# A change to a kernel

A Trainium2 kernel in Tile. Each change is traced through the code before it is run; then its result is given, and at the end why.

## The inputs

From the reference program:

~~~python
kernel_name = 'mk_macaron_d1_jaxref_r8_2745a8'
_drawn_inputs = setup_inputs
def setup_inputs(seed: int=0):
    np.random.seed(seed)
    _w = jnp.asarray
    def _L0_attn_setup():
        import jax, jax.numpy as jnp
        import numpy as np
        import math
        HIDDEN = 256
        NUM_HEADS = 16
        HEAD_SIZE = HIDDEN // NUM_HEADS
        BATCH = 2
        SEQ = 256
        key = jax.random.key(seed)
        k_x, k_wq, k_bq, k_wo, k_bo = jax.random.split(key, 5)
        scale_in = 1.0 / math.sqrt(HIDDEN)
        return {'x': jax.random.normal(k_x, (BATCH, SEQ, HIDDEN), dtype=jnp.float32), 'Wqkv': jax.random.normal(k_wq, (HIDDEN, 3 * HIDDEN), dtype=jnp.float32) * scale_in, 'bqkv': jax.random.normal(k_bq, (3 * HIDDEN,), dtype=jnp.float32) * 0.01, 'Wo': jax.random.normal(k_wo, (HIDDEN, HIDDEN), dtype=jnp.float32) * scale_in, 'bo': jax.random.normal(k_bo, (HIDDEN,), dtype=jnp.float32) * 0.01}
    _L0_attn_in = _L0_attn_setup()
    def _L0_ffn_setup():
        import jax, jax.numpy as jnp
        import numpy as np
        HIDDEN = 256
        N_EXPERTS = 8
        N_SHARED = 2
        TOP_K = 2
        MOE_FF = 176
        SHARED_FF = N_SHARED * MOE_FF
        SCALE = 2.5
        BATCH, SEQ = (2, 128)
        key = jax.random.key(seed)
        ks = jax.random.split(key, 8)
        s = 0.02
        return {'hidden_states': jax.random.normal(ks[0], (BATCH, SEQ, HIDDEN), jnp.float32), 'gate_w': jax.random.normal(ks[1], (N_EXPERTS, HIDDEN), jnp.float32) * s, 'shared_wg': jax.random.normal(ks[2], (SHARED_FF, HIDDEN), jnp.float32) * s, 'shared_wu': jax.random.normal(ks[3], (SHARED_FF, HIDDEN), jnp.float32) * s, 'shared_wd': jax.random.normal(ks[4], (HIDDEN, SHARED_FF), jnp.float32) * s, 'exp_wg': jax.random.normal(ks[5], (N_EXPERTS, MOE_FF, HIDDEN), jnp.float32) * s, 'exp_wu': jax.random.normal(ks[6], (N_EXPERTS, MOE_FF, HIDDEN), jnp.float32) * s, 'exp_wd': jax.random.normal(ks[7], (N_EXPERTS, HIDDEN, MOE_FF), jnp.float32) * s}
    _L0_ffn_in = _L0_ffn_setup()
    _d = {'L0_attn_x': _L0_attn_in['x'], 'L0_attn_Wqkv': _L0_attn_in['Wqkv'], 'L0_attn_bqkv': _L0_attn_in['bqkv'], 'L0_attn_Wo': _L0_attn_in['Wo'], 'L0_attn_bo': _L0_attn_in['bo'], 'L0_ffn_gate_w': _L0_ffn_in['gate_w'], 'L0_ffn_shared_wg': _L0_ffn_in['shared_wg'], 'L0_ffn_shared_wu': _L0_ffn_in['shared_wu'], 'L0_ffn_shared_wd': _L0_ffn_in['shared_wd'], 'L0_ffn_exp_wg': _L0_ffn_in['exp_wg'], 'L0_ffn_exp_wu': _L0_ffn_in['exp_wu'], 'L0_ffn_exp_wd': _L0_ffn_in['exp_wd']}
    _x0 = _d['L0_attn_x']
    _d['L0_attn_x'] = jax.random.normal(jax.random.fold_in(jax.random.key(seed), 1), (4, 512, 256), dtype=_x0.dtype)
    del _x0
    return _d
def setup_inputs(seed=0):
    import zlib
    import numpy as np
    out = dict(_drawn_inputs(seed))
    spreads = {}
    factors = {'L0_attn_bqkv': 4.878,
     'L0_attn_bo': 5.872,
     'L0_ffn_gate_w': 8.569,
     'L0_ffn_shared_wg': 2.893,
     'L0_ffn_shared_wu': 2.862,
     'L0_ffn_shared_wd': 2.857,
     'L0_ffn_exp_wg': 2.721,
     'L0_ffn_exp_wu': 2.692,
     'L0_ffn_exp_wd': 2.679}
    for name, (base, spread) in spreads.items():
        noise = np.random.default_rng([zlib.crc32(name.encode()), seed]).standard_normal(out[name].shape)
        drawn = base * np.exp(spread * noise) if base else spread * noise
        out[name] = jnp.asarray(drawn.astype(out[name].dtype))
    for name, factor in factors.items():
        out[name] = (out[name] * factor).astype(out[name].dtype)
    return out
~~~

## The kernel

This version passes the check below. Parts that the changes do not touch are left out, as marked.

~~~python
from contextlib import ExitStack
import concourse.bass as bass
import concourse.tile as tile
from concourse import mybir
from concourse.masks import make_causal_mask, make_identity, make_lower_triangular
from concourse._compat import with_exitstack
F32 = mybir.dt.float32
I32 = mybir.dt.int32
U32 = mybir.dt.uint32
PE = mybir.EngineType.PE
SP = mybir.EngineType.SP
AF = mybir.ActivationFunctionType
ALU = mybir.AluOpType
AX = mybir.AxisListType
PSUM = bass.MemoryType.PSUM
DRAM = bass.MemoryType.DRAM
P = 128
B = 4
S = 512
D = 256
NT = S // P
KD = D // P
# ... lines 23 to 25 left out
NH = 2
E = 8
FE = 176
FS = 352
NC = 3
G2 = 2 * FE
FH = FE // 2
T = B * S
# ... lines 34 to 40 stand in the diff
DROP = -1e30
BIG = 3e38
def rows_of(c):
    return min(P, FS - c * P)
@with_exitstack
def macaron(ctx: ExitStack, tc: tile.TileContext, x_in, wqkv_in, bqkv_in, wo_in, bo_in, gate_in,
            swg_in, swu_in, swd_in, egu_in, ewd_in, out):
    nc = tc.nc
    const = ctx.enter_context(tc.tile_pool(name="const", bufs=1))
    work = ctx.enter_context(tc.tile_pool(name="work", bufs=2))
    dram = ctx.enter_context(tc.tile_pool(name="dram", bufs=1, space=DRAM))
    ps = ctx.enter_context(tc.tile_pool(name="ps", bufs=2, space=PSUM))
    ctx.enter_context(tc.manual_schedule())
    def pair_of_banks(name):
        return ps.tile([P, 2, S], F32, tag="pair", name=name)
    def bank(name, tag="single"):
        return ps.tile([P, S], F32, tag=tag, name=name)
    def dense(name):
        return bank(name, "dense")
    xs = [const.tile([P, NT, D], F32, name=f"x{b}") for b in range(B)]
    def load_x(b, eng):
        eng.dma_start(out=xs[b], in_=x_in[b].rearrange("(n p) d -> p n d", p=P))
    gw = const.tile([P, KD, E], F32, name="gw")
    wsg = const.tile([P, KD, FS], F32, name="wsg")
    wsu = const.tile([P, KD, FS], F32, name="wsu")
    wsd = const.tile([P, NC, D], F32, name="wsd")
    wgu = const.tile([P, KD, E * G2], F32, name="wgu")
    wd = const.tile([FH, 2, E * D], F32, name="wd")
    wqkv = const.tile([P, KD, 3 * D], F32, name="wqkv")
    wo = const.tile([P, KD, D], F32, name="wo")
    bv = const.tile([P, D], F32, name="bv")
    bo = const.tile([P, D], F32, name="bo")
    bqk = const.tile([P, 2, NH], F32, name="bqk")
# ... lines 74 to 82 left out
    for lo in (0, E * G2 // 2):
        hi = lo + E * G2 // 2
        nc.sync.dma_start(out=wgu[:, :, lo:hi], in_=egu_in[:, lo:hi].rearrange("(k p) f -> p k f", p=P))
# ... lines 86 to 88 left out
    nc.sync.dma_start(out=bv, in_=bqkv_in[2 * D:3 * D].partition_broadcast(P))
    nc.sync.dma_start(out=bo, in_=bo_in.partition_broadcast(P))
    with nc.allow_non_contiguous_dma(reason="512 biases, once"):
        nc.sync.dma_start(out=bqk, in_=bqkv_in[0:2 * D].rearrange("(s h p) -> p s h", s=2, h=NH))
    ident = const.tile([P, P], F32, name="ident")
    make_identity(nc, ident)
    power = const.tile([P, NT], F32, name="power")
    nc.vector.memset(power, -0.5)
    desc = const.tile([P, NT, E], F32, name="desc")
    for e in range(E):
        nc.vector.memset(desc[:, :, e:e + 1], float(E - e))
    triangle = const.tile([P, S], F32, name="triangle")
    nc.gpsimd.memset(triangle, 0.0)
    make_causal_mask(nc, triangle[:, S - P:S], mask_val=DROP)
    later = const.tile([P, P], F32, name="later")
    make_lower_triangular(nc, later, val=1.0, diag=False)
    ones = const.tile([P, P], F32, name="ones")
    nc.gpsimd.memset(ones, 1.0)
    nfloor = const.tile([P, NT], F32, name="nfloor")
    nc.gpsimd.memset(nfloor, -MASKED)
    nc.gpsimd.affine_select(
        out=nfloor, in_=nfloor, compare_op=ALU.not_equal, fill=BIG,
        base=-(S - 1), pattern=[[P, NT]], channel_multiplier=1,
    )
    def numbers(pool, name, pattern, base=0, channel=0):
        t = pool.tile([P] + [n for _, n in pattern], F32, name=name)
        nc.gpsimd.iota(t, pattern=pattern, base=base, channel_multiplier=channel,
                       allow_small_or_imprecise_dtypes=True)
# ... lines 117 to 124 stand in the diff
    nc.gpsimd.iota(blank[:, D:D + 1], pattern=[[0, 1]], base=T, channel_multiplier=1,
                   allow_small_or_imprecise_dtypes=True)
    nc.gpsimd.memset(blank[:, D + 1:D + 2], -1.0)
    ticked = const.tile([1, 1], F32, name="ticked")
# ... lines 129 to 138 stand in the diff
    extra = const.tile([P, 2], F32, name="extra")
    qscale = const.tile([P, 2], F32, name="qscale")
    qbias = const.tile([P, 2, NH], F32, name="qbias")
    kbias = const.tile([P, 2, NH], F32, name="kbias")
    def blanks():
        nc.gpsimd.memset(va, 0.0)
        nc.gpsimd.memset(va[:, :, :, 0:1], 1.0)
        for v in range(2):
            nc.gpsimd.memset(spread[v], 0.0)
    def constants():
        blocks = ident.rearrange("p (r c) -> p r c", c=32)
        for v in range(2):
            nc.vector.tensor_reduce(own[:, v:v + 1], blocks[:, :, 16 * v:16 * v + 16], AX.XY, ALU.add)
            at0 = 16 * (1 - v)
            nc.vector.tensor_reduce(extra[:, v:v + 1], blocks[:, :, at0:at0 + 1], AX.XY, ALU.add)
        nc.vector.tensor_scalar(qscale, extra, -0.25, 0.25, ALU.mult, ALU.add)
        for v in range(2):
            nc.vector.tensor_scalar(qbias[:, v], bqk[:, 0], qscale[:, v:v + 1], None, ALU.mult)
            nc.vector.tensor_scalar(
                kbias[:, v], bqk[:, 1], own[:, v:v + 1], extra[:, v:v + 1], ALU.mult, ALU.add
            )
    stats, roots, shifts, normed = {}, {}, {}, {}
    def measure(b, tiles=range(NT)):
        if tiles[0] == 0:
            stats[b] = work.tile([P, NT, 2], F32, tag="mv", name="mv", bufs=4)
        for t in tiles:
            st = work.tile([P, 6], F32, tag="st", name="st", bufs=4)
            nc.vector.bn_stats(st, xs[b][:, t, :])
            nc.vector.bn_aggr(stats[b][:, t, :], st)
    def root(b):
        rs = work.tile([P, NT], F32, tag="rs", name="rs", bufs=4)
        nc.gpsimd.tensor_scalar(rs, stats[b][:, :, 1], EPS, None, ALU.add)
        nc.gpsimd.tensor_tensor(rs, rs, power, ALU.pow)
        roots[b] = rs
    def offset(b):
        shift = work.tile([P, NT], F32, tag="nmr", name="nmr", bufs=4)
        nc.vector.scalar_tensor_tensor(shift, stats[b][:, :, 0], -1.0, roots[b], ALU.mult, ALU.mult)
        shifts[b] = shift
    def scale(b, tiles=range(NT), pool=None):
        if tiles[0] == 0:
            normed[b] = (pool or work).tile([P, NT, W], F32, tag="xn", name="xn", bufs=4 if pool else 2)
        for t in tiles:
            nc.scalar.activation(
                normed[b][:, t, 0:D], xs[b][:, t, :], AF.Identity,
                bias=shifts[b][:, t:t + 1], scale=roots[b][:, t:t + 1],
            )
    def transposed(src, k, dst):
        pt = dense("pt")
        for t in range(NT):
# ... lines 188 to 195 stand in the diff
        tc.add_to_no_dep_group(group, ins)
        members.append(ins)
    def tick():
        nc.gpsimd.memset(ticked, 0.0)
    def after(ins, others):
        for o in others:
            tc.add_manual_dep(ins, o.name, SYNC, reason="rows written through indices")
    def small(tag, shape=(P, NT, E)):
        return work.tile(list(shape), F32, tag=tag, name=tag)
    def over(v):
        return v.unsqueeze(2).to_broadcast([P, NT, E])
    def logits(b, half):
        if half == 0:
            tops[b] = {"pl": dense("pl")[:, 0:NT * E].rearrange("p (t e) -> p t e", e=E)}
        pl = tops[b]["pl"]
        for t in (2 * half, 2 * half + 1):
            for k in range(KD):
                nc.tensor.matmul(
                    pl[:, t, :], lhsT=rowsT[b][:, k, t * P:(t + 1) * P], rhs=gw[:, k, :],
                    start=(k == 0), stop=(k == KD - 1),
                )
    def sigmoid(b, i):
        r = tops[b]
        if i == 0:
            r["sc"] = small("r_sc")
            nc.vector.tensor_scalar(r["sc"], r["pl"], -80.0, None, ALU.max)
            nc.scalar.activation(r["sc"], r["sc"], AF.Exp, scale=-1.0)
        else:
            nc.vector.tensor_scalar(r["sc"], r["sc"], 1.0, None, ALU.add)
            nc.vector.reciprocal(r["sc"], r["sc"])
    def top(b, n):
        r = tops[b]
        if n == 0:
            r["best"] = small("r_best", (P, 2, NT))
            r["hot"] = small("r_hot", (P, 2, NT, E))
            src = r["sc"]
        else:
            src = small("r_rest")
            nc.vector.scalar_tensor_tensor(src, r["hot"][:, 0], -4.0, r["sc"], ALU.mult, ALU.add)
        m = r["best"][:, n]
        nc.vector.tensor_reduce(m, src, AX.X, ALU.max)
        eq = small("r_eq")
        nc.vector.tensor_tensor(eq, src, over(m), ALU.is_equal)
        nc.vector.tensor_tensor(eq, eq, desc, ALU.mult)
# ... lines 240 to 264 stand in the diff
        nc.tensor.matmul(pp, lhsT=ones, rhs=cum.rearrange("p t e -> p (t e)"), start=False, stop=True)
        row = small("r_row")
        nc.vector.tensor_tensor(row, pp.rearrange("p (t e) -> p t e", e=E), first_row, ALU.add)
        sel = small("r_sel", (P, 2, NT, E))
        nc.vector.tensor_tensor(sel, r["hot"], row.unsqueeze(1).to_broadcast([P, 2, NT, E]), ALU.mult)
        dest = small("r_dest", (P, 2, NT))
# ... lines 271 to 277 stand in the diff
        rec = small("r_rec", (P, NT))
        nc.vector.reciprocal(rec, den)
        g = work.tile([P, 2, NT], F32, tag="gate", name="gate", bufs=B + 1)
# ... lines 281 to 293 stand in the diff
        return nc.values_load(
# ... lines 295 to 354 stand in the diff
                    nc.tensor.transpose(pt[:, i, k], xb[:, i, k * P:(k + 1) * P], ident)
            xT = fp.tile([P, 2, KD, P], F32, tag="xT", name="xT", bufs=2)
# ... lines 357 to 365 stand in the diff
                to[:, 0:n], second[:, 0:n], float(T), xb[:, 0:n, D], ALU.mult, ALU.add
# ... lines 367 to 376 stand in the diff
                        start=(k == 0), stop=(k == KD - 1),
                    )
            a = fp.tile([P, 2, FE], F32, tag="ab", name="ab", bufs=2)
            nc.scalar.activation(a[:, 0:n], gu[:, 0:n, 0:FE], AF.Silu)
            hb = fp.tile([P, 2, FE], F32, tag="hb", name="hb", bufs=2)
# ... lines 382 to 388 stand in the diff
                    nc.tensor.transpose(pt[:, i, c], hb[:, i, c * FH:(c + 1) * FH], ident)
            hT = fp.tile([FH, 2, 2, P], F32, tag="hT", name="hT", bufs=2)
# ... lines 391 to 400 stand in the diff
                        start=(c == 0), stop=(c == 1),
                    )
            y = fp.tile([P, 2, D], F32, tag="yb", name="yb", bufs=3)
# ... lines 404 to 415 stand in the diff
            if s + AHEAD < N:
                load(s + AHEAD)
# ... lines 418 to 451 stand in the diff
            in_=xs[b][:, 2 * q:2 * q + 2],
        )
    hs, halves, pending, waiting = {}, {}, [], []
    UNITS = NC + 2
    def shared(b, i, silu):
        xnT = rowsT[b]
        if i < NC:
            c, m = i, rows_of(i)
            gs = pair_of_banks("gs")
            for n, w in ((0, wsg), (1, wsu)):
                for k in range(KD):
                    nc.tensor.matmul(
                        gs[:m, n], lhsT=w[:, k, c * P:c * P + m], rhs=xnT[:, k, :],
                        start=(k == 0), stop=(k == KD - 1),
                    )
            def gated():
                h = hs[b, c] = work.tile([P, S], F32, tag="h", name="h", bufs=NC + 1)
# ... lines 469 to 471 left out
                else:
                    nc.scalar.activation(h[:m], gs[:m, 0], AF.Tanh, scale=0.5)
                    nc.vector.scalar_tensor_tensor(h[:m], h[:m], 1.0, gs[:m, 0], ALU.add, ALU.mult)
                nc.vector.tensor_tensor(h[:m], h[:m], gs[:m, 1], ALU.mult)
            return gated
        q = i - NC
        po = dense("po").rearrange("p (i d) -> p i d", d=D)
        for i in range(2):
            t = 2 * q + i
            for c in range(NC):
                m = rows_of(c)
                nc.tensor.matmul(
                    po[:, i, :], lhsT=hs[b, c][:m, t * P:(t + 1) * P], rhs=wsd[:m, c, :],
                    start=(c == 0), stop=(c == NC - 1),
                )
        def added():
            xv = xs[b][:, 2 * q:2 * q + 2, :]
            nc.vector.scalar_tensor_tensor(xv, po, halves[b], xv, ALU.mult, ALU.add)
        return added
    def flush():
        while pending:
            pending.pop(0)()
    def fill(silu=True, lag=1):
        flush()
        pending.append(shared(*waiting.pop(0), silu))
        if not lag:
            flush()
    def wait_with(b):
        waiting.extend((b, i) for i in range(UNITS))
    LEAD = 10
    PER = 2 * NT
    TILES = [0, 3, 2, 1]
    def attention(ap, beside):
        xnTs, qs, ks, mxs, oTs, prs, os = {}, {}, {}, {}, {}, {}, {}
        wes, sums, ats, aTs, avs = {}, {}, {}, {}, {}
        def turn_in(b, k):
            if k == 0:
                xnTs[b] = work.tile([P, KD, S], F32, tag="xnT", name="xnT")
            transposed(normed[b], k, xnTs[b])
        def project(b, half, s):
            xnT = xnTs[b]
            pq = dense("pq")
            for k in range(KD):
                c0 = s * D + half * P
                nc.tensor.matmul(
                    pq, lhsT=wqkv[:, k, c0:c0 + P], rhs=xnT[:, k, :], start=(k == 0), stop=(k == KD - 1)
                )
            name = ("qT", "kT")[s]
            to = ap.tile([P, 2, S], F32, tag=name, name=name, bufs=3)
            for v in range(2):
                if s == 0:
                    nc.vector.tensor_scalar(
                        to[:, v], pq, qscale[:, v:v + 1], qbias[:, v, half:half + 1], ALU.mult, ALU.add
                    )
                else:
                    nc.scalar.activation(
                        to[:, v], pq, AF.Identity, bias=kbias[:, v, half:half + 1], scale=own[:, v:v + 1]
                    )
            (qs, ks)[s][b, half] = to
        def values(b, i):
            xnT = xnTs[b]
# ... lines 533 to 554 left out
        def rows(r):
            return slice(32 * r, 32 * r + 32)
        def max_pair(w, pair):
            b, g, t = w // 16, w // 4 % 4, TILES[w % 4]
            half, v, n = g // 2, g % 2, (t + 1) * P
# ... lines 560 to 587 left out
        def exp_pair(w, pair):
            b, g, c = w // 16, w // 4 % 4, w % 4
            half, v, n = g // 2, g % 2, S - c * P
# ... lines 591 to 605 left out
        def weigh(j, part):
            b, g = j // 4, j % 4
            if part == 0:
                avs[j] = dense("av")
            av = avs[j]
            for c in (2 * part, 2 * part + 1):
                pr = prs.pop(4 * j + c)
                for r in range(4):
                    nc.tensor.matmul(
                        av[rows(r), c * P:S], lhsT=va[:, c, 4 * g + r, :], rhs=pr[:, r],
                        start=(c == 0), stop=(c == NT - 1),
                    )
            if part == 1:
                if g == 0:
                    oTs[b] = ap.tile([P, NG, S], F32, tag="oT", name="oT")
                nc.scalar.copy(oTs[b][:, g, :], av)
# ... lines 622 to 640 left out
                ats[b] = ap.tile([P, NT, D], F32, tag="at", name="at")
# ... lines 642 to 652 left out
        def turn(b, k):
            if k == 0:
                aTs[b] = work.tile([P, KD, S], F32, tag="fT", name="aT")
            transposed(ats[b], k, aTs[b])
        def output(b, i):
            aT = aTs[b]
            py = dense("py").rearrange("p (j d) -> p j d", d=D)
# ... lines 660 to 666 left out
            xv = xs[b][:, 2 * i:2 * i + 2]
            nc.vector.tensor_tensor(xv, xv, py, ALU.add)
        def at_round(s, f, *args):
            beside.setdefault(s, []).append((f, args))
        NW = 16 * B
        for b in range(B):
            r0 = 4 * PER * b
            last = b == B - 1
            if b > 0:
                for s, f, *args in (
# ... lines 677 to 679 left out
                ):
                    at_round(r0 + s, f, b, *args)
            for s, f, *args in (
                (7, behind), (9, bias, 0), (11, bias, 1), (22, masked_weight),
                (24, masked, 0), (26, masked, 1), (28, masked, 2), (30, masked, 3),
            ):
                at_round(r0 + s, f, b, *args)
            if not last:
                for s, f, *args in (
                    (36, normalize, 0), (37, normalize, 1), (38, normalize, 2), (39, normalize, 3),
                    (41, turn, 0), (42, turn, 1), (44, output, 0), (45, output, 1),
                ):
                    at_round(r0 + s, f, b, *args)
        for j in range(4 * B):
            at_round(PER * j + PER - 1 - LEAD, spread_out, j)
            at_round(PER * j - 2, shift, j)
            if j < 4 * B - 1:
                at_round(PER * j + 8, weigh, j, 0)
                at_round(PER * j + 10, weigh, j, 1)
        def run(first, end):
            for s in range(first, end):
# ... lines 701 to 705 left out
                for f, args in beside.get(s, []):
                    f(*args)
        fetch(0, 0)
        fill()
        for t in (0, 1):
            merge(0, 0, t)
            measure(0, (t,))
        for i in range(NT, 2 * NT):
            weighted(0, 0, i)
            joined(0, 0, i)
        fill()
        measure(0, (2, 3))
        root(0)
        fill()
        offset(0)
        scale(0)
        for k in range(KD):
            turn_in(0, k)
        project(0, 0, 0)
        project(0, 0, 1)
        at_round(-9, fill)
        at_round(-7, flush)
        at_round(-7, project, 0, 1, 0)
        at_round(-5, project, 0, 1, 1)
        at_round(-3, values, 0, 0)
        at_round(-1, values, 0, 1)
# ... lines 732 to 753 stand in the diff
        fill()
# ... lines 755 to 763 stand in the diff
        transposed(normed[b], k, rowsT[b])
    def start(fp):
        def turned(b):
            for k in range(KD):
                turn_out(b, k, None if b == B - 1 else fp)
        def scored(b):
            for half in range(2):
                logits(b, half)
        def choose(b):
# ... lines 773 to 785 stand in the diff
        def units(n):
            for _ in range(n):
                fill()
        for b in range(B):
            wait_with(b)
        measure(0)
        root(0)
        measure(1, (0, 1))
        offset(0)
        scale(0, pool=fp)
        measure(1, (2, 3))
        root(1)
        blanks()
        turned(0)
        offset(1)
        scale(1, pool=fp)
# ... lines 802 to 807 stand in the diff
        units(1)
        offset(2)
        scale(2, pool=fp)
# ... lines 811 to 818 stand in the diff
        offset(3)
        scale(3, pool=fp)
        units(1)
        scatter(1)
        scored(2)
        sigmoid(2, 0)
        units(1)
        choose(2)
        units(1)
        turned(3)
        scatter(2)
        scored(3)
        sigmoid(3, 0)
        units(1)
        choose(3)
        units(1)
# ... lines 835 to 846 stand in the diff
    def fetch_kept(b):
# ... lines 848 to 854 stand in the diff
    for b in range(1, B):
        r0 = 8 * NT * b
        at_round(r0 - 41, fetch, 0, b)
        for i in range(2 * NT):
            at_round(r0 - 36 + i, weighted, 0, b, i)
            at_round(r0 - 35 + i, joined, 0, b, i)
        for t in range(NT):
            at_round(r0 - 28 + t, measure, b, (t,))
        at_round(r0 - 24, root, b)
        at_round(r0 - 22, offset, b)
        for i in range(2):
            at_round(r0 - 20 + i, scale, b, (2 * i, 2 * i + 1))
    for b in range(B - 1):
        r0 = 8 * NT * b
        for t in range(NT):
            at_round(r0 + 46 + t, measure, b, (t,))
        at_round(r0 + 50, root, b)
        at_round(r0 + 52, offset, b)
        for i in range(2):
            at_round(r0 + 53 + i, scale, b, (2 * i, 2 * i + 1))
            at_round(r0 + 55 + i, turn_out, b, i)
            at_round(r0 + 59 + i, logits, b, i)
        at_round(r0 + 61, sigmoid, b, 0)
        at_round(r0 + 62, sigmoid, b, 1)
# ... lines 879 to 890 stand in the diff
    at_round(89, keep, 1)
    at_round(104, fetch_kept, 1)
    at_round(117, wait_with, 1)
    for s in (118, 121, 124, 127):
        at_round(s, fill, False)
    at_round(127, wait_with, 2)
    at_round(127, wait_with, 3)
    with tc.tile_pool(name="attention", bufs=1) as ap:
# ... lines 899 to 939 stand in the diff
    from concourse.bass_utils import run_bass_kernel_spmd
    a = {k.split("_", 1)[1]: np.asarray(v) for k, v in inputs.items()}
    heads = np.arange(D).reshape(NH, 4, 2, HD).transpose(0, 2, 1, 3).reshape(D)
    cols = np.concatenate([np.arange(2 * D), 2 * D + heads])
    given = {
        "x": a["attn_x"],
        "wqkv": a["attn_Wqkv"][:, cols],
# ... lines 947 to 949 left out
        "gate": a["ffn_gate_w"].T,
        "swg": a["ffn_shared_wg"].T,
        "swu": a["ffn_shared_wu"].T,
        "swd": a["ffn_shared_wd"].T,
        "egu": np.concatenate([a["ffn_exp_wg"], a["ffn_exp_wu"]], axis=1).reshape(E * G2, D).T,
        "ewd": a["ffn_exp_wd"].transpose(2, 0, 1).reshape(FE, E * D),
    }
    nc = bacc.Bacc("TRN2", target_bir_lowering=False, num_devices=1)
    arrays, args = {}, []
    for name, v in given.items():
        v = np.ascontiguousarray(v)
        arrays[f"in_{name}"] = v
        args.append(nc.dram_tensor(f"in_{name}", v.shape, mybir.dt.from_np(v.dtype), kind="ExternalInput").ap())
    args.append(nc.dram_tensor("out", (B, S, D), F32, kind="ExternalOutput").ap())
    with tile.TileContext(nc) as tc:
        macaron(tc, *args)
    r = run_bass_kernel_spmd(nc, [arrays], core_ids=[0])
    return r.results[0]["out"]
~~~

## The check

Each version is built for the chip and then run in the instruction-level simulator with its race detector on. The run must end, and the outputs must be finite and agree with the reference within bounds. A version can fail by a data race, a semaphore race, a deadlock, NaN or inf, wrong values, a read of memory that it has not written, or a refusal by the build. The simulator fills memory that was never written with NaN and refuses most reads of bytes that still belong to an earlier tile. Tile gives a tile its slot at its first write; tiles of one tag take their slots in the order in which the code first writes them, while other ready work may be reordered; a deadlock over slots is found when the kernel is built.

## Change 1, to the kernel above

~~~diff
--- before.py
+++ after.py
@@ -34,7 +34,10 @@
 W = D + 16
 ROWS = T + P
 PADROW = E * ROWS
-NB = T * 2 // P + E - 1
+GROUPS = [range(B), range(B - 1), range(B - 1, B)]
+FIRST, MOST, LAST = range(3)
+NBS = [len(bs) * S * 2 // P + E - 1 for bs in GROUPS]
+NB = max(NBS)
 EPS = 1e-5
 SCALE = 2.5
 MASKED = -10000.0
@@ -117,8 +120,8 @@
         return t
     token = numbers(const, "token", [[P, B * NT]], channel=1)
     first_row = numbers(const, "first_row", [[0, NT], [ROWS, E]])
-    filled = numbers(const, "filled", [[0, E], [P, T // P]])
-    block = numbers(const, "block", [[1, NB], [0, E]])
+    filled = numbers(const, "filled", [[P, T // P]])
+    block = numbers(const, "block", [[1, NB]])
     block_row = numbers(const, "block_row", [[P, NB]])
     blank = const.tile([P, W], F32, name="blank")
     nc.gpsimd.memset(blank, 0.0)
@@ -129,10 +132,9 @@
     warm = const.tile([P, 1], F32, name="warm")
     nc.scalar.activation(warm, ones[:, 0:1], AF.Exp)
     dispatched, returned = {}, {}
-    for layer in (0, 2):
-        dispatched[layer] = dram.tile([PADROW + P, W], F32, name=f"dispatched{layer}")
-        returned[layer] = dram.tile([2 * T, D], F32, name=f"returned{layer}")
-        nc.sync.dma_start(out=dispatched[layer][PADROW:PADROW + P, :], in_=blank)
+    for g in range(len(GROUPS)):
+        dispatched[g] = dram.tile([PADROW + P, W], F32, name=f"dispatched{g}")
+        returned[g] = dram.tile([2 * T, D], F32, name=f"returned{g}")
     va = const.tile([P, NT, H, 32], F32, name="va")
     spread = [const.tile([P, NT, 4, 32], F32, name=f"spread{v}") for v in range(2)]
     own = const.tile([P, 2], F32, name="own")
@@ -188,8 +190,8 @@
             nc.tensor.transpose(pt[:, t * P:(t + 1) * P], src[:, t, k * P:(k + 1) * P], ident)
         nc.scalar.copy(dst[:, k, :], pt)
     rowsT, counts, gates, tops = {}, {}, {}, {}
-    moves = {0: [], 2: []}
-    backs = {0: [], 2: []}
+    moves = [[] for _ in GROUPS]
+    backs = [[] for _ in GROUPS]
     SYNC = mybir.DependencyInfo(mybir.DependencyClass.Sync, mybir.DependencyReason.DATA)
     def apart(group, members, ins):
         tc.declare_no_dep(ins, group=group, reason="distinct rows")
@@ -240,25 +242,27 @@
         km = r[n] = small(f"r_km{n}", (P, NT))
         nc.vector.tensor_reduce(km, eq, AX.X, ALU.max)
         nc.vector.tensor_tensor(r["hot"][:, n], eq, over(km), ALU.is_equal)
-    def count(layer, b):
+    def count(group, b):
         r = tops[b]
         r["both"] = small("r_both")
         nc.vector.tensor_tensor(r["both"], r["hot"][:, 0], r["hot"][:, 1], ALU.add)
-        if b == 0:
-            counts[layer] = const.tile([P, B * NT + 1, E], F32, name=f"counts{layer}")
-            nc.vector.memset(counts[layer][:, 0], 0.0)
-        cum = counts[layer]
+        bs = GROUPS[group]
+        if b == bs[0]:
+            counts[group] = const.tile([P, len(bs) * NT + 1, E], F32, name=f"counts{group}")
+            nc.vector.memset(counts[group][:, 0], 0.0)
+        cum = counts[group]
         for t in range(NT):
-            n = b * NT + t
+            n = (b - bs[0]) * NT + t
             nc.vector.tensor_tensor(cum[:, n + 1], cum[:, n], r["both"][:, t], ALU.add)
     def label(b):
         xn = normed[b]
         nc.gpsimd.memset(xn[:, :, D + 2:W], 0.0)
         nc.gpsimd.tensor_copy(xn[:, :, D], token[:, NT * b:NT * (b + 1)])
         nc.gpsimd.tensor_copy(xn[:, :, D + 1], tops[b][0])
-    def rank(layer, b):
+    def rank(group, b):
         r = tops[b]
-        cum = counts[layer][:, b * NT:(b + 1) * NT]
+        n = (b - GROUPS[group][0]) * NT
+        cum = counts[group][:, n:n + NT]
         pp = dense("pp")[:, 0:NT * E]
         both = r["both"]
         nc.tensor.matmul(pp, lhsT=later, rhs=both.rearrange("p t e -> p (t e)"), start=True, stop=False)
@@ -271,7 +275,7 @@
         nc.vector.tensor_reduce(dest, sel, AX.X, ALU.add)
         at = r["at"] = work.tile([P, 2, NT], U32, tag="r_at", name="r_at")
         nc.vector.tensor_copy(at, dest)
-    def gate(layer, b):
+    def gate(group, b):
         best = tops[b]["best"]
         den = small("r_den", (P, NT))
         nc.vector.scalar_tensor_tensor(den, best[:, 0], 1e-20, best[:, 1], ALU.add, ALU.add)
@@ -281,13 +285,13 @@
         nc.vector.scalar_tensor_tensor(
             g, best, 0.5 * SCALE, rec.unsqueeze(1).to_broadcast([P, 2, NT]), ALU.mult, ALU.mult
         )
-        gates[layer, b] = g
-    def send(layer, b, i):
+        gates[group, b] = g
+    def send(group, b, i):
         t, n = i // 2, i % 2
         at = tops[b]["at"]
         tick()
-        apart(f"moved{layer}", moves[layer], nc.gpsimd.indirect_dma_start(
-            out=dispatched[layer][:], out_offset=bass.IndirectOffsetOnAxis(ap=at[:, n, t:t + 1], axis=0),
+        apart(f"moved{group}", moves[group], nc.gpsimd.indirect_dma_start(
+            out=dispatched[group][:], out_offset=bass.IndirectOffsetOnAxis(ap=at[:, n, t:t + 1], axis=0),
             in_=normed[b][:, t, :], in_offset=None,
         ).ins)
     def value(ap, engine, top):
@@ -295,60 +299,72 @@
             ap, engines=[engine], min_val=0, max_val=top,
             skip_runtime_bounds_check_because="the table is made from counts that add up to the tokens",
         )
-    def plan(fp, layer):
-        def small(name, shape, dt=F32):
-            return fp.tile(list(shape), dt, tag=name, name=name)
+    tables = {}
+    def plan(group, pool=None):
+        nb, tiles = NBS[group], len(GROUPS[group]) * NT
+        spare, used = None if pool else work.tile([P, S], F32, tag="h", name="spare", bufs=NC + 1), [0]
+        def small(name, shape, dt=F32, keep=False):
+            if pool or keep:
+                return (pool or work).tile(list(shape), dt, tag=f"p_{name}{group}", name=f"p_{name}", bufs=1)
+            n = shape[1] * (shape[2] if len(shape) > 2 else 1)
+            lo, used[0] = used[0], used[0] + n
+            t = spare[:, lo:lo + n]
+            return t.rearrange("p (a b) -> p a b", b=shape[2]) if len(shape) > 2 else t
         total = dense("total")[:, 0:E]
-        nc.tensor.matmul(total, lhsT=ones, rhs=counts[layer][:, B * NT], start=True, stop=True)
-        pads = small("p_pads", (P, E), I32)
+        nc.tensor.matmul(total, lhsT=ones, rhs=counts[group][:, tiles], start=True, stop=True)
+        apart(f"moved{group}", moves[group], nc.sync.dma_start(
+            out=dispatched[group][PADROW:PADROW + P, :], in_=blank
+        ).ins)
+        pads = small("pads", (P, E), I32, True)
         nc.vector.tensor_tensor(pads, total, first_row[:, 0], ALU.add)
         for e in range(E):
             r = value(pads[0:1, e:e + 1], SP, PADROW - P)
-            apart(f"moved{layer}", moves[layer], nc.sync.dma_start(
-                out=dispatched[layer][bass.ds(r, P), :], in_=blank
+            apart(f"moved{group}", moves[group], nc.sync.dma_start(
+                out=dispatched[group][bass.ds(r, P), :], in_=blank
             ).ins)
-        more = small("p_more", (P, E, T // P))
+        more = small("more", (P, E, tiles))
         nc.vector.tensor_tensor(
-            more, total.unsqueeze(2).to_broadcast([P, E, T // P]), filled, ALU.is_gt
+            more, total.unsqueeze(2).to_broadcast([P, E, tiles]),
+            filled[:, 0:tiles].unsqueeze(1).to_broadcast([P, E, tiles]), ALU.is_gt,
         )
-        need = small("p_need", (P, E))
+        need = small("need", (P, E))
         nc.vector.tensor_reduce(need, more, AX.X, ALU.add)
-        end = small("p_end", (P, E))
+        end = small("end", (P, E))
         nc.vector.tensor_tensor_scan(end, ones[:, 0:E], need, 0.0, ALU.mult, ALU.add)
-        ends = end.unsqueeze(1).to_broadcast([P, NB, E])
-        past = small("p_past", (P, NB, E))
-        nc.vector.tensor_tensor(past, block, ends, ALU.is_ge)
-        ex = small("p_ex", (P, NB))
+        ends = end.unsqueeze(1).to_broadcast([P, nb, E])
+        past = small("past", (P, nb, E))
+        nc.vector.tensor_tensor(past, block[:, 0:nb].unsqueeze(2).to_broadcast([P, nb, E]), ends, ALU.is_ge)
+        ex = small("ex", (P, nb))
         nc.vector.tensor_reduce(ex, past, AX.X, ALU.add)
         nc.vector.tensor_tensor(past, past, ends, ALU.mult)
-        st = small("p_st", (P, NB))
+        st = small("st", (P, nb))
         nc.vector.tensor_reduce(st, past, AX.X, ALU.max)
-        row = small("p_row", (P, NB))
-        nc.vector.scalar_tensor_tensor(row, st, -float(P), block_row, ALU.mult, ALU.add)
+        row = small("row", (P, nb))
+        nc.vector.scalar_tensor_tensor(row, st, -float(P), block_row[:, 0:nb], ALU.mult, ALU.add)
         nc.vector.scalar_tensor_tensor(row, ex, float(ROWS), row, ALU.mult, ALU.add)
-        rows_i = small("p_rows", (P, NB), I32)
+        rows_i = small("rows", (P, nb), I32, True)
         nc.vector.tensor_scalar(rows_i, row, float(PADROW), None, ALU.min)
-        gu_i = small("p_gu", (P, NB), I32)
+        gu_i = small("gu", (P, nb), I32, True)
         nc.vector.tensor_scalar(gu_i, ex, E - 1.0, float(G2), ALU.min, ALU.mult)
-        d_i = small("p_d", (P, NB), I32)
+        d_i = small("d", (P, nb), I32, True)
         nc.vector.tensor_scalar(d_i, ex, E - 1.0, float(D), ALU.min, ALU.mult)
-        number = small("p_number", (P, NB))
+        number = small("number", (P, nb), keep=True)
         nc.vector.tensor_scalar(number, ex, -1.0, float(E), ALU.mult, ALU.add)
-        return rows_i, gu_i, d_i, number
-    NPAIRS = (NB + 1) // 2
-    def experts(fp, layer, table, filled_steps):
-        rows_i, gu_i, d_i, number = table
-        pairs = [list(range(j, min(j + 2, NB))) for j in range(0, NB, 2)]
+        tables[group] = rows_i, gu_i, d_i, number
+    def experts(fp, groups, beside):
+        pairs = [(g, list(range(j, min(j + 2, NBS[g])))) for g in groups for j in range(0, NBS[g], 2)]
         xbs, ids, xTs, hbs, hTs = {}, {}, {}, {}, {}
         def load(p):
+            g, js = pairs[p]
             xb = fp.tile([P, 2, W], F32, tag="xb", name="xb", bufs=5)
-            for i, j in enumerate(pairs[p]):
-                r = value(rows_i[0:1, j:j + 1], SP, PADROW)
-                ins = nc.sync.dma_start(out=xb[:, i], in_=dispatched[layer][bass.ds(r, P), :]).ins
-                after(ins, moves[layer])
+            for i, j in enumerate(js):
+                r = value(tables[g][0][0:1, j:j + 1], SP, PADROW)
+                ins = nc.sync.dma_start(out=xb[:, i], in_=dispatched[g][bass.ds(r, P), :]).ins
+                after(ins, moves[g])
             xbs[p] = xb
         def turn_rows(p):
-            xb, n = xbs.pop(p), len(pairs[p])
+            g, js = pairs[p]
+            xb, n, j = xbs.pop(p), len(js), js[0]
             pt = bank("xt").rearrange("p (i k q) -> p i k q", i=2, k=KD)
             for i in range(n):
                 for k in range(KD):
@@ -357,9 +373,8 @@
             nc.scalar.copy(xT[:, 0:n], pt[:, 0:n])
             xTs[p] = xT
             second = fp.tile([P, 2], F32, tag="second", name="second", bufs=3)
-            j = pairs[p][0]
             nc.vector.tensor_tensor(
-                second[:, 0:n], xb[:, 0:n, D + 1], number[:, j:j + n], ALU.not_equal
+                second[:, 0:n], xb[:, 0:n, D + 1], tables[g][3][:, j:j + n], ALU.not_equal
             )
             to = fp.tile([P, 2], U32, tag="to", name="to", bufs=6)
             nc.vector.scalar_tensor_tensor(
@@ -367,10 +382,11 @@
             )
             ids[p] = to
         def gate_up(p):
-            xT, n = xTs.pop(p), len(pairs[p])
+            g, js = pairs[p]
+            xT, n = xTs.pop(p), len(js)
             gu = pair_of_banks("gu")
-            for i, j in enumerate(pairs[p]):
-                o = value(gu_i[0:1, j:j + 1], PE, (E - 1) * G2)
+            for i, j in enumerate(js):
+                o = value(tables[g][1][0:1, j:j + 1], PE, (E - 1) * G2)
                 for k in range(KD):
                     nc.tensor.matmul(
                         gu[:, i, 0:G2], lhsT=xT[:, i, k], rhs=wgu[:, k, bass.ds(o, G2)],
@@ -382,7 +398,7 @@
             nc.vector.tensor_tensor(hb[:, 0:n], a[:, 0:n], gu[:, 0:n, FE:G2], ALU.mult)
             hbs[p] = hb
         def turn_hidden(p):
-            hb, n = hbs.pop(p), len(pairs[p])
+            hb, n = hbs.pop(p), len(pairs[p][1])
             pt = dense("ht")[0:FH].rearrange("p (i c q) -> p i c q", i=2, c=2)
             for i in range(n):
                 for c in range(2):
@@ -391,10 +407,11 @@
             nc.vector.tensor_copy(hT[:, 0:n], pt[:, 0:n])
             hTs[p] = hT
         def down(p):
-            hT, n, to = hTs.pop(p), len(pairs[p]), ids.pop(p)
+            g, js = pairs[p]
+            hT, n, to = hTs.pop(p), len(js), ids.pop(p)
             py = bank("yb").rearrange("p (i d) -> p i d", d=D)
-            for i, j in enumerate(pairs[p]):
-                o = value(d_i[0:1, j:j + 1], PE, (E - 1) * D)
+            for i, j in enumerate(js):
+                o = value(tables[g][2][0:1, j:j + 1], PE, (E - 1) * D)
                 for c in range(2):
                     nc.tensor.matmul(
                         py[:, i], lhsT=hT[:, i, c], rhs=wd[:, c, bass.ds(o, D)],
@@ -404,12 +421,12 @@
             nc.scalar.copy(y[:, 0:n], py[:, 0:n])
             for i in range(n):
                 tick()
-                apart(f"back{layer}", backs[layer], nc.gpsimd.indirect_dma_start(
-                    out=returned[layer][:], out_offset=bass.IndirectOffsetOnAxis(ap=to[:, i:i + 1], axis=0),
+                apart(f"back{g}", backs[g], nc.gpsimd.indirect_dma_start(
+                    out=returned[g][:], out_offset=bass.IndirectOffsetOnAxis(ap=to[:, i:i + 1], axis=0),
                     in_=y[:, i], in_offset=None, bounds_check=2 * T - 1, oob_is_err=False,
                 ).ins)
         AHEAD = 3
-        N = NPAIRS
+        N = len(pairs)
         for p in range(AHEAD):
             load(p)
         for s in range(N + 3):
@@ -418,34 +435,34 @@
             for f, p in ((turn_rows, s), (gate_up, s - 1), (turn_hidden, s - 2), (down, s - 3)):
                 if 0 <= p < N:
                     f(p)
-            if s in filled_steps:
-                fill()
+            for f, *args in beside.get(s, ()):
+                f(*args)
     fetched = {}
-    def fetch(layer, b, pool=None):
-        ys = fetched[layer, b] = (pool or work).tile(
+    def fetch(group, b, pool=None, both=False):
+        ys = fetched[group, b] = (pool or work).tile(
             [P, 2, NT, D], F32, tag="ys", name="ys", bufs=B if pool else 1
         )
         for q in range(NT // 2):
             for n in range(2):
                 lo = n * T + b * S + 2 * q * P
-                ins = (nc.scalar if pool and n else nc.sync).dma_start(
+                ins = (nc.scalar if both and n else nc.sync).dma_start(
                     out=ys[:, n, 2 * q:2 * q + 2],
-                    in_=returned[layer][lo:lo + 2 * P, :].rearrange("(t p) d -> p t d", p=P),
+                    in_=returned[group][lo:lo + 2 * P, :].rearrange("(t p) d -> p t d", p=P),
                 ).ins
-                after(ins, backs[layer])
-    def merge(layer, b, t):
+                after(ins, backs[group])
+    def merge(group, b, t):
         for n in range(2):
             nc.vector.scalar_tensor_tensor(
-                xs[b][:, t], fetched[layer, b][:, n, t], gates[layer, b][:, n, t:t + 1], xs[b][:, t],
+                xs[b][:, t], fetched[group, b][:, n, t], gates[group, b][:, n, t:t + 1], xs[b][:, t],
                 ALU.mult, ALU.add,
             )
-    def weighted(layer, b, i):
+    def weighted(group, b, i):
         t, n = i // 2, i % 2
-        y = fetched[layer, b][:, n, t]
-        nc.scalar.mul(y, y, gates[layer, b][:, n, t:t + 1])
-    def joined(layer, b, i):
+        y = fetched[group, b][:, n, t]
+        nc.scalar.mul(y, y, gates[group, b][:, n, t:t + 1])
+    def joined(group, b, i):
         t, n = i // 2, i % 2
-        nc.gpsimd.tensor_tensor(xs[b][:, t], xs[b][:, t], fetched[layer, b][:, n, t], ALU.add)
+        nc.gpsimd.tensor_tensor(xs[b][:, t], xs[b][:, t], fetched[group, b][:, n, t], ALU.add)
     def store(b, q):
         nc.sync.dma_start(
             out=out[b, 2 * q * P:(2 * q + 2) * P, :].rearrange("(n p) d -> p n d", p=P),
@@ -732,22 +749,24 @@
         run(-LEAD, 2 * NW)
         b, j = B - 1, 4 * B - 1
         top(b - 1, 1)
-        count(2, b - 1)
+        count(MOST, b - 1)
         label(b - 1)
         weigh(j, 0)
+        weigh(j, 1)
         fill()
-        weigh(j, 1)
+        rank(MOST, b - 1)
+        for i in range(2 * NT):
+            send(MOST, b - 1, i)
+        gate(MOST, b - 1)
+        fill()
         normalize(b, 0)
         normalize(b, 1)
-        rank(2, b - 1)
-        for i in range(2 * NT):
-            send(2, b - 1, i)
-        gate(2, b - 1)
-        fill()
         normalize(b, 2)
         normalize(b, 3)
+        fill()
         for k in range(KD):
             turn(b, k)
+        plan(MOST)
         fill()
         output(b, 0)
         measure(b, (0, 1))
@@ -755,9 +774,6 @@
         output(b, 1)
         measure(b, (2, 3))
         root(b)
-        fill()
-        offset(b)
-        scale(b)
     def turn_out(b, k, pool=None, tag="fT"):
         if k == 0:
             rowsT[b] = (pool or work).tile([P, KD, S], F32, tag=tag, name="fT", bufs=B - 1 if pool else 2)
@@ -773,13 +789,13 @@
             sigmoid(b, 1)
             for n in range(2):
                 top(b, n)
-            count(0, b)
+            count(FIRST, b)
             label(b)
         def scatter(b):
-            rank(0, b)
+            rank(FIRST, b)
             for i in range(2 * NT):
-                send(0, b, i)
-            gate(0, b)
+                send(FIRST, b, i)
+            gate(FIRST, b)
         def wide(n):
             for _ in range(n):
                 fill(True)
@@ -802,6 +818,8 @@
         scored(0)
         measure(2)
         root(2)
+        measure(3)
+        root(3)
         sigmoid(0, 0)
         turned(1)
         choose(0)
@@ -811,8 +829,6 @@
         scored(1)
         scatter(0)
         sigmoid(1, 0)
-        measure(3)
-        root(3)
         units(1)
         choose(1)
         turned(2)
@@ -835,12 +851,11 @@
         scatter(3)
         units(1)
         flush()
-        table = plan(fp, 0)
+        plan(FIRST, fp)
         units(2)
         constants()
         units(3)
         flush()
-        return table
     kept = dram.tile([P, KD, S], F32, name="kept")
     def keep(b):
         nc.sync.dma_start(out=kept, in_=rowsT[b])
@@ -848,7 +863,9 @@
         rowsT[b] = work.tile([P, KD, S], F32, tag="xnT", name="kT")
         nc.sync.dma_start(out=rowsT[b], in_=kept)
     with tc.tile_pool(name="experts0", bufs=1) as fp:
-        experts(fp, 0, start(fp), (NPAIRS, NPAIRS + 1, NPAIRS + 2))
+        start(fp)
+        n = (NBS[FIRST] + 1) // 2
+        experts(fp, [FIRST], {s: [(fill,)] for s in (n, n + 1, n + 2)})
     beside = {}
     def at_round(s, f, *args):
         beside.setdefault(s, []).append((f, args))
@@ -879,12 +896,12 @@
         at_round(r0 + 63, top, b, 0)
         if b < B - 2:
             at_round(r0 + 64, top, b, 1)
-            at_round(r0 + 65, count, 2, b)
+            at_round(r0 + 65, count, MOST, b)
             at_round(r0 + 65, label, b)
-            at_round(r0 + 67, rank, 2, b)
+            at_round(r0 + 67, rank, MOST, b)
             for i in range(2 * NT):
-                at_round(r0 + 68 + i, send, 2, b, i)
-            at_round(r0 + 77, gate, 2, b)
+                at_round(r0 + 68 + i, send, MOST, b, i)
+            at_round(r0 + 77, gate, MOST, b)
     at_round(59, wait_with, 0)
     for s in (63, 67, 71, 75, 79):
         at_round(s, fill, False, 0)
@@ -899,41 +916,46 @@
         attention(ap, beside)
     with tc.tile_pool(name="experts2", bufs=1) as fp:
         b = B - 1
-        fill()
+        steps = {}
+        def at_step(s, f, *args):
+            steps.setdefault(s, []).append((f, *args))
+        at_step(0, offset, b)
+        at_step(0, scale, b)
+        at_step(0, fill)
+        at_step(1, flush)
         for k in range(KD):
-            turn_out(b, k, tag="xnT")
+            at_step(2, turn_out, b, k, None, "xnT")
         for half in range(2):
-            logits(b, half)
-        sigmoid(b, 0)
-        fill()
-        sigmoid(b, 1)
+            at_step(3, logits, b, half)
+        at_step(4, sigmoid, b, 0)
+        at_step(5, sigmoid, b, 1)
         for n in range(2):
-            top(b, n)
-        count(2, b)
-        label(b)
-        fill()
-        rank(2, b)
+            at_step(5 + n, top, b, n)
+        at_step(6, count, LAST, b)
+        at_step(6, label, b)
+        at_step(7, rank, LAST, b)
         for i in range(2 * NT):
-            send(2, b, i)
-        gate(2, b)
-        fill()
-        flush()
-        table = plan(fp, 2)
-        fill()
-        experts(fp, 2, table, (0,))
-        flush()
-        for b in range(B):
-            fetch(2, b, fp)
-        for b in range(B):
-            for q in range(NT // 2):
-                merge(2, b, 2 * q)
-                if q == 0:
-                    merge(2, b, 1)
-                else:
-                    for i in (2 * NT - 2, 2 * NT - 1):
-                        weighted(2, b, i)
-                        joined(2, b, i)
-                store(b, q)
+            at_step(8 + i // 2, send, LAST, b, i)
+        at_step(8, gate, LAST, b)
+        at_step(9, plan, LAST, fp)
+        for s in (10, 11, 12, 13, 14):
+            at_step(s, fill)
+        at_step(15, flush)
+        n = (NBS[MOST] + 1) // 2 + 2
+        for c in range(B - 1):
+            at_step(n + c, fetch, MOST, c, fp)
+            for t in range(NT):
+                at_step(n + 2 + 2 * c + t // 2, merge, MOST, c, t)
+                if t % 2:
+                    at_step(n + 2 + 2 * c + t // 2, store, c, t // 2)
+        experts(fp, [MOST, LAST], steps)
+        fetch(LAST, b, fp, True)
+        for q in range(NT // 2):
+            merge(LAST, b, 2 * q)
+            for i in (4 * q + 2, 4 * q + 3):
+                weighted(LAST, b, i)
+                joined(LAST, b, i)
+            store(b, q)
 def kernel(**inputs):
     import numpy as np
     import concourse.bacc as bacc
~~~

### Trace

1. The hunks in order.
- Constants: GROUPS, NBS and NB = max(NBS).
- `filled` and `block` lose their E axis.
- DRAM `dispatched` and `returned` become three each; the early pad-block DMA goes.
- `moves`/`backs` become lists of three.
- count/rank/gate/send are indexed by group.
- `plan` takes scratch from a `spare` tile of tag "h" when it has no pool, blanks the pad block, and stores `tables`.
- `experts` runs over groups with callbacks by step.
- `fetch` gains `both`.
- Attention tail: rank, send and plan(MOST) come earlier; offset and scale of batch 3 leave.
- `start`: measure(3)/root(3) move up.
- The last phase becomes a step table.

2. Constants. NBS = [4*512*2/128+7, 3*512*2/128+7, 512*2/128+7] = [39, 31, 15]; NB = 39 as before. `filled` holds 0,128,..,1920 and `block` 0..38. In `plan`, `filled[:, 0:tiles].unsqueeze(1).to_broadcast([P, E, tiles])` compares total with 128*t. For MOST an expert receives at most 1536 rows = 12*128, so 12 entries are enough; LAST has at most 512 = 4*128. `more` has one PSUM input (total) and one SBUF input, which the Trainium skill's PSUM page allows for VectorE. No operand is illegal here.

3. Does spare hold its slices? For MOST: more 8*12 = 96, need 8, end 8, past 31*8 = 248, ex 31, st 31, row 31: 453 of 512 floats. All are F32; the I32 tiles and `number` have keep and get own tags `p_pads1` and so on. Each slice is written whole before it is read: more→need→end→past→ex→past→st→row. The line `spare, used = None if pool else ..., [0]` parses as (conditional, [0]).

4. Can tag "h" (4 slots) deadlock? The queue of units is counted first. Batch 1 is queued at round 117 and four fills follow, leaving (1,4); batches 2 and 3 add ten: 11 units. Tail fills: after weigh (1,4), after gate (2,0), after normalize (2,1), after plan (2,2), before output(b,1) (2,3). Step 0 takes (2,4), steps 10–14 take (3,0)–(3,4). The total is 11, so no pop from an empty list and nothing left out. First writes under "h": h(1,0..2), h(2,0) at the third fill's flush, then spare, then h(2,1), h(2,2). The h(1,*) tiles have their last read in the matmuls of (1,4), earlier in the code. Spare therefore finds a freed slot, and h(2,1), h(2,2) find two more. h(3,0) comes at step 11, after (2,4) has read batch 2. No cycle arises.

5. PSUM "dense" (two slots). In the tail, av closes at weigh(j,1); (1,4)'s po stays open until the next fill, and rank's pp takes the other slot and is read at once. turn and total run while only a gs pair is open. In experts: pl opens at step 3 and is read at step 4, after one ht; that makes two. (3,3)'s po opens at step 13, ht at 14 takes the other slot, then flush, then (3,4)'s po, ht at 15, flush. "pair": gs(10) is open while gu(11) takes gu(10)'s slot; then flush, then gs(11). There is never a third open tile. Lines 622–652 (normalize) are mostly left out; the earlier tail ran normalize with both a po and a gs pending, at different calls, and the printed lines show nothing that conflicts.

6. Who initialises `dispatched`? Blocks of an expert read rows up to the next multiple of 128 past total; blanks cover total..total+127. Expert 7's worst blank ends at 7*2176+2048+128 = 17408 = PADROW, so it does not touch the pad block. Unused blocks give min(row, PADROW), written by the DMA now in `plan`, with `apart` appending it to moves[group]. Could a load overtake it? `after(ins, moves[g])` runs over that list with SYNC edges, provided the list is full at load time.
MOST: all 24 sends and plan precede `experts`. LAST: pairs 0..15 are MOST, 16..23 LAST; load(16) is called at s = 13. Sends fall at steps 8 + i//2 = 8..11, plan at 9. The list is full before 13, and tables[LAST] exists.

7. Batch 3's chain across steps. offset, scale at 0 (roots[3] is set in the tail); turn_out 2; logits 3; sigmoid 0 at 4; sigmoid 1 and top 0 at 5; at 6 top 1 was appended before count, then label, which reads tops[b][0] from top 0; rank 7; send and gate 8. Each name has its writer earlier. count(LAST): b == bs[0] = 3 makes 5 columns, column 0 zeroed; columns 1..4 filled; rank reads 0..3; plan reads 4. For MOST, batch 2 fills 9..12, rank reads 8..11, plan reads 12. The fills of batch 3 start at 10, after rowsT[3] from step 2.

8. Return path. Row ids remain global tokens (`token[:, NT * b:...]`), so `lo = n * T + b * S + ...` still matches; blank rows map to 2T+p and are dropped by bounds_check. returned[MOST] has no rows for batch 3, and only c = 0..2 are fetched; returned[LAST] is read only for b = 3. Does a fetch see every scatter? n = 16 + 2 = 18; down(15), the last MOST pair, runs at s = 18 (s-3 = 15) and callbacks follow it in that step. fetch(MOST,0) at 18 therefore sees the full backs[MOST]. Merges run to 18+2+4+1 = 25, inside range(27). fetch(LAST) follows the loop, after down(23) at 26. ys uses four slots for four fetches.

9. SP queue. load(22), load(23) sit behind fetches that wait on scatters of pair 15; those need only loads already issued. plan(LAST)'s value loads at step 9 wait on count from step 6, itself fed by earlier work. No instruction waits on a later one of its own queue.

10. Final sums. Batch 2's shared results are added by the flush at step 1, batch 3's at 15; scale(3) reads xs[3] at step 0, before those additions. The final loop for LAST covers t = 2q by merge and t = 2q+1 by i = 4q+2, 4q+3, then stores. Stores for c follow merges of both tiles of the half. gate tag has 5 slots with 3+1 gates live. In `start`, measure(3)/root(3) still precede offset(3), and mv and rs have four slots.

11. Space: const shrinks by 448 and 1092 bytes and gains 32 for counts; work gains about 528 before padding. No growth worth a sum.

12. Weighing: no fault survives. The riskiest new access is the LAST load interleaved with sends of the same phase; `at_step(8 + i // 2, send, LAST, b, i)` ending at 11 against load(16) at 13, with `after(ins, moves[g])`, closes it. The residual risk is in left-out lines and slot handling of spare. The forecast is that the version should pass.

Verdict before the run: it passes the check (chance of passing: 83 in 100).

### Result

The version passed the check. It also gave the right result on a Trainium2 chip.

## Why change 1 passed

A near version deadlocked:

~~~text
DeadlockException: Deadlock detected!
Tile pp_5229 (needed by I-5230, InstMatmult from kernel.py::268) is waiting for a slot of tag 'dense' of pool 'ps' (bufs=2); all of that tag's slots are held by av_5212, po_5222.
If the tiles on a line above must be live at the same time, raise bufs= for their tag or give some of them another tag.
  line 985, in kernel: with tile.TileContext(nc) as tc:
~~~

From that version to this one:

~~~diff
--- before.py
+++ after.py
@@ -753,4 +753,5 @@
         label(b - 1)
         weigh(j, 0)
+        weigh(j, 1)
         fill()
         rank(MOST, b - 1)
@@ -758,5 +759,4 @@
             send(MOST, b - 1, i)
         gate(MOST, b - 1)
-        weigh(j, 1)
         fill()
         normalize(b, 0)
@@ -922,5 +922,6 @@
         at_step(0, offset, b)
         at_step(0, scale, b)
-        at_step(1, fill)
+        at_step(0, fill)
+        at_step(1, flush)
         for k in range(KD):
             at_step(2, turn_out, b, k, None, "xnT")
~~~

The place where this could most easily have broken is the pool tag "dense", which has two slots (`bufs=2`).

In the attention tail, `weigh(j, 0)` opens av. Its last read, `nc.scalar.copy(oTs[b][:, g, :], av)`, stands under `if part == 1`. The next `fill()` issues unit (1, 4), whose po stays unread until a later flush. `rank(MOST, b - 1)` then asks for pp.

In the passing version `weigh(j, 1)` stands before that `fill()`, so av is read out first, and po and pp fill the two slots.

The near version put `weigh(j, 1)` after `gate(MOST, b - 1)`. Its message names exactly this: pp_5229 waits for "dense", held by av_5212 and po_5222. Both readers that would free them, `weigh(j, 1)` and the next `fill()`, come after pp in the code. The message shows that neither reader was moved ahead of pp, so nothing frees a slot. The rule comes from the message and the check's text on slots; the Trainium skill is not needed.

Hunk 3 likely removes a second such cycle: with `at_step(1, fill)`, po of (2, 4) would stay pending to step 10, pl opens at step 3, and ht at step 4 would be third. Not run.

The trace in hindsight. Step 5 decided it: "av closes at weigh(j,1)", then po of (1, 4) and pp make two, which is the very trio in the near version's message. It also found that pl at step 3 and one ht make two, which depends on the flush at step 1.

Recounted: 31 and 15 blocks, 16 and 8 pairs, 11 units for 11 fills, 453 floats of `spare`, 17408 for the last blank, `load(16)` at step 13 after the last send at 11, merges to step 25 of steps 0 to 26.

Step 5 rested partly on left-out lines of `normalize`, and said so. The pass settles for the checker that doubt and the one about the slot of `spare` in step 12.

To carry over. When work is moved between calls that open and close tiles of a tag with two slots, list at each first write the tiles whose last read stands later in the code, deferred closures such as `pending` included. A third such tile is a deadlock at build when, as in the near version, no reader that would free a slot can be moved ahead of that first write.
